# A change to a kernel

A Trainium2 kernel in raw Bass. Each change is traced through the code before it is run; then its result is given, and at the end why.

## The inputs

The reference program's inputs, by name, type and shape:

~~~text
x: float32 [32, 56, 128]
ctx_1024: float32 [32, 1500, 128]
mask_BxS2_bk0: bool [32, 1500]
mask_BxS_ik0: int32 [32, 56]
L0_xattn_Wq: float32 [128, 8]
L0_xattn_bq: float32 [8]
L0_xattn_Wk: float32 [128, 8]
L0_xattn_bk: float32 [8]
L0_xattn_Wv: float32 [128, 8]
L0_xattn_bv: float32 [8]
L0_xattn_Wout: float32 [128, 128]
L0_xattn_bout: float32 [128]
L0_ffn_router_w: float32 [7, 128]
L0_ffn_w_gate: float32 [7, 128, 512]
L0_ffn_w_up: float32 [7, 128, 512]
L0_ffn_w_down: float32 [7, 512, 128]
L0_ffn_sw_gate: float32 [1, 128, 512]
L0_ffn_sw_up: float32 [1, 128, 512]
L0_ffn_sw_down: float32 [1, 512, 128]
L1_xattn_Wq: float32 [128, 1024]
L1_xattn_Wkv: float32 [128, 2048]
L1_xattn_Wout: float32 [1024, 128]
L1_xattn_bout: float32 [128]
L1_ffn_W1: float32 [128, 512]
L1_ffn_b1: float32 [512]
L1_ffn_W2: float32 [512, 128]
L1_ffn_b2: float32 [128]
L2_xattn_Wk1: float32 [16, 128, 8]
L2_xattn_Wv1: float32 [16, 128, 8]
L2_xattn_Wq1: float32 [16, 128, 8]
L2_xattn_Wo1: float32 [128, 128]
L2_xattn_bo1: float32 [128]
L2_xattn_Wk2: float32 [16, 128, 8]
L2_xattn_Wv2: float32 [16, 128, 8]
L2_xattn_Wq2: float32 [16, 128, 8]
L2_xattn_Wo2: float32 [128, 128]
L2_xattn_bo2: float32 [128]
L2_xattn_Wf: float32 [128, 128]
L2_xattn_bf: float32 [128]
L2_xattn_g1: float32 [128]
L2_xattn_b1: float32 [128]
L2_xattn_g2: float32 [128]
L2_xattn_b2: float32 [128]
L2_xattn_g3: float32 [128]
L2_xattn_b3: float32 [128]
L2_ffn_w1: float32 [512, 128]
L2_ffn_conv_w: float32 [512, 1, 3]
L2_ffn_conv_b: float32 [512]
L2_ffn_w2: float32 [128, 512]
L3_xattn_inv_scale_factor: float32 [1, 1]
L3_xattn_ln1_w: float32 [128]
L3_xattn_ln1_b: float32 [128]
L3_xattn_ln2_w: float32 [128]
L3_xattn_ln2_b: float32 [128]
L3_xattn_ln3_w: float32 [128]
L3_xattn_ln3_b: float32 [128]
L3_xattn_ln4_w: float32 [128]
L3_xattn_ln4_b: float32 [128]
L3_ffn_task_ids: int32 [4]
L3_ffn_gw1: float32 [128, 256]
L3_ffn_gb1: float32 [256]
L3_ffn_gw2: float32 [256, 8]
L3_ffn_gb2: float32 [8]
L3_ffn_We1: float32 [8, 128, 256]
L3_ffn_be1: float32 [8, 256]
L3_ffn_We2: float32 [8, 256, 128]
L3_ffn_be2: float32 [8, 128]
L3_ffn_Ws1: float32 [128, 256]
L3_ffn_bs1: float32 [256]
L3_ffn_Ws2: float32 [256, 128]
L3_ffn_bs2: float32 [128]
~~~

## The kernel

This version passes the check below. Parts that the changes do not touch are left out, as marked.

~~~python
from contextlib import ExitStack
import concourse.bass as bass
import concourse.mybir as mybir
import numpy as np
F32 = mybir.dt.float32
BF16 = mybir.dt.bfloat16
I32 = mybir.dt.int32
ALU = mybir.AluOpType
ACT = mybir.ActivationFunctionType
AX = mybir.AxisListType
B = 32
S = 56
# ... lines 13 to 19 left out
HQ = H * S
# ... lines 21 to 23 left out
HALF = HQ // 2
# ... lines 25 to 38 left out
    def ps(self, name, cols=512, dtype=F32, parts=128):
        return self.stack.enter_context(self.nc.psum_tensor(name, [parts, cols], dtype))
    def sem(self, name):
        sem = self.nc.alloc_semaphore(name)
        self.used.append(sem)
        return sem
# ... lines 45 to 50 left out
    def __init__(self, eng, sem, base=0):
        self.eng, self.sem, self.base, self.n = eng, sem, base, 0
# ... lines 53 to 101 left out
def layernorm(nc, c, name, src, dst, eps, gamma=None, beta=None, add_to=None, double=False, twice=False,
# ... lines 103 to 107 left out
    with Space(nc) as sp_:
# ... lines 109 to 122 left out
        with nc.Block() as block:
# ... lines 124 to 136 left out
            def _(act):
                act.wait_ge(offset_ready, 2 * k + 1)
                for g in (0, 1):
                    t0, n = groups[g]
                    for t in range(n):
                        m = act.activation(rows[:, t0 + t, :], x_ps[g][:, t * 128:(t + 1) * 128], ACT.Identity,
                                           bias=offset[:, t0 + t:t0 + t + 1], scale=rstd[:, t0 + t:t0 + t + 1])
                    m.then_inc(first_rows, 1)
                if add_to is None:
                    for g in (0, 1):
# ... lines 147 to 150 left out
                        else:
                            act.activation(dst[:, s], y_ps[g][:, 0:n], ACT.Identity, bias=beta, scale=gamma)
# ... lines 153 to 227 left out
def early_tensors(nc, c, glob, i):
# ... lines 229 to 231 left out
    for k in ("wq", "wk", "wv", "wo"):
# ... lines 233 to 257 left out
        self.sem = nc.alloc_semaphore("early_loaded")
# ... lines 259 to 269 left out
def wait(eng, sem, value):
    if not isinstance(value, int) or value > 0:
        eng.wait_ge(sem, value)
# ... lines 273 to 289 left out
def split_experts(nc, c, name, src, spec):
# ... lines 291 to 298 left out
    with Space(nc) as sp_:
# ... lines 300 to 310 left out
        u_ps = [sp_.ps(f"{name}_u{i}") for i in range(2)]
# ... lines 312 to 314 left out
        def sem(n):
            return sp_.sem(f"{name}_{n}")
# ... lines 317 to 332 left out
        with nc.Block() as block:
            @block.tensor
            def _(pe):
# ... lines 336 to 339 left out
                def up(m):
# ... lines 341 to 346 left out
                    if glu:
                        wait(pe, hid_ready, m - 1)
                        product(u_ps[m % 2], "wu", e, j, x_hi[:, cols(ch)], x_lo[:, cols(ch)])
# ... lines 350 to 369 left out
            def _(act):
# ... lines 371 to 381 left out
                for m in range(ALL):
# ... lines 383 to 392 left out
                    kw = {} if b1 is None else {"bias": b1[:, n:n + 1]}
# ... lines 394 to 412 left out
            def _(dve):
# ... lines 414 to 422 left out
                def hidden(m):
                    dve.wait_ge(act_done, m + 1)
                    wait(dve, down_done, m - RH + 1)
                    dve.tensor_tensor(hid[m % RH][:, :], act_out[m % RA][:, :], u_ps[m % 2][:, 0:CH], ALU.mult
                                      ).then_inc(hid_ready, 1)
                def collect(ch, e, st):
                    y = y_ps[(E * ch + e) % 2][:, 0:CH]
                    bias = b2[:, e:e + 1] if b2 is not None else 0.0
                    dve.wait_ge(down_done, UNITS * ch + HT * (e + 1))
                    if e < EG:
                        dve.wait_ge(gate_ready, EG * ch + e + 1)
                        dst = acc if e == 0 else gated[e % 2]
                        st.link(dve.scalar_tensor_tensor(dst[:, :], y, bias, gate_sb[(EG * ch + e) % 2][:, :], ALU.add, ALU.mult))
                        if e > 0:
                            st.link(dve.tensor_tensor(acc[:, :], acc[:, :], gated[e % 2][:, :], ALU.add))
                    elif e > 0:
                        st.link(dve.scalar_tensor_tensor(acc[:, :], y, bias, acc[:, :], ALU.add, ALU.add))
# ... lines 440 to 442 left out
                    elif e == E - 1:
                        st.link(dve.scalar_tensor_tensor(out, y, bias, out, ALU.add, ALU.add))
# ... lines 445 to 483 left out
def router(nc, c, name, src, spec, gatesT, sel, loaded, on_sync=None):
# ... lines 485 to 489 left out
    with Space(nc) as sp_:
# ... lines 491 to 504 left out
        def sem(n):
            return sp_.sem(f"{name}_{n}")
# ... lines 507 to 512 left out
        with nc.Block() as block:
# ... lines 514 to 557 left out
            def _(act):
                if deep:
                    for n in range(HT * NCH):
                        ch, j = divmod(n, HT)
                        act.wait_ge(up_done, n + 1)
                        act.activation(hid[:, j, ch * CH:(ch + 1) * CH], up_ps[n % 2][:, 0:CH], ACT.Gelu,
                                       bias=gb1[:, j:j + 1]).then_inc(hid_done, 1)
# ... lines 565 to 634 left out
def held_attention(nc, space, i):
    return {
        "ctx": [space.sb(f"L1_ctx{k}", [KP, KT, D]) for k in range(2)],
        "ctx_loaded": [nc.alloc_semaphore(f"L1_ctx_loaded{k}") for k in range(2)],
        "mask": space.sb("L1_mask", [128, B * QT], I32),
        "bias": space.sb("L1_bias", [128, 1]),
        "loaded": nc.alloc_semaphore("L1_held_loaded")}
def load_held(sp, held, i):
# ... lines 643 to 646 left out
    sp.dma_start(held["bias"][:, :], i["L1_bout"]).then_inc(held["loaded"], 16)
# ... lines 648 to 657 left out
def layer1_attention(nc, c, i, held):
    with Space(nc) as sp_:
        left, right = sp_.sb("L1_left", [128, H, D]), sp_.sb("L1_right", [128, H, D])
        w_loaded = [sp_.sem(f"L1_w_loaded{k}") for k in range(2)]
        def weights(sp):
            for k, (l, r) in enumerate((("wqT", "wkT"), ("wvT", "wo"))):
# ... lines 664 to 668 left out
def layer1_ffn(nc, c, i, held):
    layernorm(nc, c, "L1f_ln", c["xT"], c["hT"], 1e-5)
    split_experts(nc, c, "L1f", c["hT"], {"E": 1, "hid": 4, "func": ACT.Relu, "b1": held["b1"], "b2": held["b2"],
# ... lines 672 to 742 left out
    def wait(self, eng, n):
        eng.wait_ge(self.loaded[n % self.R], 64 * (n // self.R + 1))
# ... lines 745 to 747 left out
def paired_head(nc, c, name, ring, q_pad, o_all, mode):
# ... lines 749 to 752 left out
    with Space(nc) as sp_:
# ... lines 754 to 756 left out
        o_sb = sp_.sb(f"{name}_o", [128, D])
        recip = sp_.sb(f"{name}_recip", [128, 1])
        bias = [sp_.sb(f"{name}_bias{r}", [128, 1]) for r in range(2)]
# ... lines 760 to 769 left out
        o_ps = sp_.ps(f"{name}_o_ps")
        q_ps = [s_ps[:, 0:512], s_ps[:, 512:1024], s_ps[:, 1024:1536], pt_ps[0][:, :]]
        def sem(n):
            return sp_.sem(f"{name}_{n}")
# ... lines 774 to 782 left out
        with nc.Block() as block:
# ... lines 784 to 790 left out
            def _(pe):
# ... lines 792 to 825 left out
                def weighted(n, g):
# ... lines 827 to 829 left out
                    for t in range(4 * g, 4 * g + 4):
                        for k in range(2):
                            m = pe.matmul(o_ps[64 * k:64 * k + 64, 0:D + 1], probsT[n % 2][:, t, 64 * k:64 * k + 64],
# ... lines 833 to 836 left out
                def out_turned(n):
                    pe.wait_ge(o_ready, n + 1)
                    pe.transpose(o_ps[:, 256:384], o_sb[:, :], c["ident"][:, :]).then_inc(ot_done, 1)
# ... lines 840 to 863 left out
            def _(act):
# ... lines 865 to 874 left out
                def exps(n):
# ... lines 876 to 879 left out
                    if normed:
                        shift = mode["shift"][:, n:n + 1]
                        act.activation(tmp[:, 0:1], top[:, 3:4], ACT.Identity, bias=shift).then_inc(bias_step, 1)
                        act.wait_ge(bias_step, 2 * n + 1)
                        act.activation(bias[n % 2][:, :], tmp[:, 0:1], ACT.Identity, bias=shift, scale=-1.0
# ... lines 885 to 887 left out
                    for i in range(3):
                        act.activation(probs[n % 2][:, i * 500:(i + 1) * 500], s_ps[:, i * 512:i * 512 + 500], ACT.Exp,
                                       bias=bias[n % 2][:, :], **kw).then_inc(exp_done, 1)
                def output(n):
                    act.wait_ge(ot_done, n + 1)
                    act.copy(o_all[:, 2 * n * S:2 * (n + 1) * S].rearrange("p (k q) -> p k q", k=2),
                             o_ps[:, 256:384].rearrange("p (k q) -> p k q", k=2)[:, :, 0:S]).then_inc(ot_read, 1)
# ... lines 895 to 925 left out
            def _(dve):
# ... lines 927 to 951 left out
                def scales(n):
# ... lines 953 to 957 left out
                    dve.tensor_tensor(bias[n % 2][:, :], tmp[:, 1:2], scale[n % 2][:, :], ALU.mult
# ... lines 959 to 972 left out
                def normalise(n):
                    dve.wait_ge(av_done, n + 1)
                    st.link(dve.reciprocal(recip[:, :], o_ps[:, D:D + 1]))
                    wait(dve, ot_done, n)
                    dve.tensor_scalar(o_sb[:, :], o_ps[:, 0:D], recip[:, :], None, ALU.mult).then_inc(o_ready, 1)
# ... lines 978 to 1111 left out
def layer0_attention(nc, c, i):
    with Space(nc) as sp_:
# ... lines 1114 to 1118 left out
        w = {k: sp_.sb(f"L0x_{k}", s) for k, s in (
            ("wqT", [8, D]), ("wkT", [8, D]), ("bq", [8, 1]), ("bk", [8, 1]), ("bq_wide", [8, 128]), ("g", [128, D]),
            ("kbq", [128, 1]), ("qbk", [128, 2]), ("wvT", [128, D]), ("wo", [128, D]), ("bv", [128, 1]),
# ... lines 1122 to 1125 left out
        def next_loads(sp):
            ring.load(sp, 1)
            for k in ("wvT", "wo", "bv", "bo"):
# ... lines 1129 to 1149 left out
        with Space(nc) as w_:
# ... lines 1151 to 1154 left out
            with nc.Block() as block:
                @block.tensor
                def _(pe):
                    pe.wait_ge(w["out_loaded"], 64)
                    pe.matmul(ps[:, 0:D], w["wvT"][:, :], w["wo"][:, :], start=True, stop=True)
                    pe.matmul(ps1[:, 0:1], w["wo"][:, :], w["bv"][:, :], start=True, stop=True).then_inc(heads_made, 1)
# ... lines 1161 to 1224 left out
def heads_attention(nc, c, name, ctx_dram, src, left, right, w_loaded, scale, held, ct_dram):
# ... lines 1226 to 1240 left out
    ctx, ctx_loaded, bias = held["ctx"], held["ctx_loaded"], held["bias"][:, :]
    with Space(nc) as sp_:
# ... lines 1243 to 1269 left out
        def sem(n):
            return sp_.sem(f"{name}_{n}")
# ... lines 1272 to 1297 left out
        with nc.Block() as block:
# ... lines 1299 to 1435 left out
            def _(act):
# ... lines 1437 to 1449 left out
                def exps(g):
                    at = g % (2 * TILES)
                    act.wait_ge(least_done, g + 1)
                    act.activation(probs[g % RP][:, :], probs[g % RP][:, :], ACT.Exp, bias=least[:, at:at + 1], scale=-1.0,
# ... lines 1454 to 1521 left out
            def _(dve):
                def unit(n):
                    p, s_, kind, k = UNITS[n]
                    if kind == "finish":
                        dve.wait_ge(unit_full, n + 1)
                        dst = c["xT"][:, (p - 1) * 2 * S:p * 2 * S]
                        dve.scalar_tensor_tensor(dst, prep_ps[:, 0:2 * S], bias, dst, ALU.add, ALU.add
# ... lines 1529 to 1670 left out
def narrow_heads_attention(nc, c, name, src, scale, bias, dst, stacks):
# ... lines 1672 to 1702 left out
    for kind, k, f, n in PROLOGUE + [x[1:] for b in range(B + 1) for x in planned(b) if b < B or x[1] == "out"]:
        turn[kind, k, n] = (f, used[f])
        used[f] += 1
    with Space(nc) as sp_:
        wq, wo, own = c[f"{name}_wq"], c[f"{name}_wo"], c[f"{name}_own"]
# ... lines 1708 to 1717 left out
        unit_ps = {"u": sp_.ps(f"{name}_u"), "m0": sp_.ps(f"{name}_m0", 1024), "m1": sp_.ps(f"{name}_m1", 1024)}
        score_ps = [sp_.ps(f"{name}_score{k}") for k in range(2)]
        acc_ps = sp_.ps(f"{name}_acc")
        def sem(n):
            return sp_.sem(f"{name}_{n}")
# ... lines 1723 to 1728 left out
        acc_read, heads_ready, dve_step = sem("acc_read"), sem("heads_ready"), sem("dve_step")
# ... lines 1730 to 1739 left out
        with nc.Block() as block:
# ... lines 1741 to 1746 left out
            def _(pe):
                def unit(kind, k, n):
# ... lines 1749 to 1768 left out
                    else:
                        pe.wait_ge(heads_ready, n + 1)
                        m = pe.matmul(ps[:, 0:S], wo[:, :], heads[:, :], start=True, stop=True)
# ... lines 1772 to 1835 left out
            def _(act):
                def unit(kind, k, n):
# ... lines 1838 to 1846 left out
                    else:
                        act.activation(dst[:, n * S:(n + 1) * S], ps[:, 0:S], ACT.Relu, bias=bias).then_inc(free[f], 1)
# ... lines 1849 to 1903 left out
                    if b + 2 < B:
                        pool.wait_ge(sum_step, STEPS * b + sum_steps(0))
                        spread(b + 2)
                        pool.wait_ge(q_step, 2 * (b + 2) + 2)
                    for j in (1, 2, 3):
                        add(b, j)
            @block.vector
            def _(dve):
                def unit(kind, k, n):
                    f, u = turn[kind, k, n]
                    ps = unit_ps[f]
                    if kind == "max":
                        dve.wait_ge(full[f], u + 1)
                        p = parts(k)[0][0]
                        v = ps[0:PW, :].rearrange("p (i n) -> p i n", i=2)[:, :, 0:TK]
                        if k == MAXU - 1:
                            dve.tensor_reduce(max3[n % 2][:, p, 1:2], v[:, 0, :], AX.X, ALU.max).then_inc(free[f], 1)
                        elif k % 3 < 2:
                            dve.tensor_reduce(max3[n % 2][:, p, 0:1], v, AX.XY, ALU.max).then_inc(free[f], 1)
                        else:
                            dve.tensor_reduce(max3[n % 2][:, p:p + 2, 1], v, AX.X, ALU.max).then_inc(free[f], 1)
                        if k == MAXU - 1:
                            dve.wait_ge(free[f], u + 1)
                            dve.tensor_reduce(negmax[:, 96:R], max3[n % 2][:, :, :], AX.X, ALU.max,
                                              negate=True).then_inc(negmax_ready, 1)
                    elif kind == "negmax":
                        dve.wait_ge(full[f], u + 1)
                        dve.tensor_tensor(
                            q_top[n % RK][96:R, :].rearrange("r (p c) -> r p c", p=P),
                            ps[96:R, 0:PW].rearrange("r (o c) -> r o c", o=1).broadcast_to([P, P, PW]),
                            delta[96:R, :].rearrange("r (p o) -> r p o", o=1).broadcast_to([P, P, PW]), ALU.mult
                        ).then_inc(free[f], 1)
                st = Steps(dve, dve_step)
                def own_heads(b):
                    dve.wait_ge(av_done, KT * (b + 1))
                    acc = acc_ps[:, 0:2 * GW].rearrange("r (x h s) -> r x h s", x=2, h=4)
                    st.link(dve.tensor_scalar(pair[:, :, :], acc[:, :, 0, :], own[:, 0:1], None, ALU.mult))
                    for h in (1, 2):
                        st.link(dve.scalar_tensor_tensor(pair[:, :, :], acc[:, :, h, :], own[:, h:h + 1], pair[:, :, :],
                                                         ALU.mult, ALU.add))
                    dve.scalar_tensor_tensor(pair[:, :, :], acc[:, :, 3, :], own[:, 3:4], pair[:, :, :],
                                             ALU.mult, ALU.add).then_inc(acc_read, 1)
                def divide(b):
                    dve.wait_ge(acc_read, b + 1)
                    st.link(dve.reciprocal(recip[:, :], pair[:, 1, :]))
                    wait(dve, full["u"], turn["out", 0, b - 1][1] + 1 if b else 0)
                    dve.tensor_tensor(heads[:, :], pair[:, 0, :], recip[:, :], ALU.mult).then_inc(heads_ready, 1)
                dve.memset(negmax[:, :], 0.0)
                dve.memset(v_one[:, :], 1.0)
                dve.tensor_copy(delta[96:R, :], c["ident"][96:R, 96:R]).then_inc(consts_ready, 1)
                dve.wait_ge(consts_ready, 1)
                stacks["one_rows"](dve, 0).then_inc(ones_ready, 1)
                for kind, k, f, n in PROLOGUE:
                    unit(kind, k, n)
                for b in range(B):
                    for s in range(3 * KT):
                        if s == 2 and b > 0:
                            own_heads(b - 1)
                        if s == 6 and b > 0:
                            divide(b - 1)
                        for s_, kind, k, f, n in planned(b):
                            if s_ == s:
                                unit(kind, k, n)
                own_heads(B - 1)
                divide(B - 1)
def self_attention(nc, c, name, src, scale, bias, causal, a_all, ct, ct_loaded, load_ct, k_dram, v_dram, stored):
    J, G, GW = H // 2, H // 4, 4 * S
    with Space(nc) as sp_:
        wq, wk, wv, wo = [c[f"{name}_w{k}"] for k in "qkvo"]
        own, cw, own4 = c[f"{name}_own"], c[f"{name}_cw"], c["L2b_own"]
        q_all, k_all = sp_.sb(f"{name}_qall", [128, T]), sp_.sb(f"{name}_kall", [128, T])
        v_all = sp_.sb(f"{name}_vall", [S, B, D])
        q_own = [sp_.sb(f"{name}_qown{k}", [128, HQ]) for k in range(2)]
        v_one = sp_.sb(f"{name}_vone", [S, 32])
        p_sb = [sp_.sb(f"{name}_p{k}", [2 * S, J, S]) for k in range(2)]
        top = sp_.sb(f"{name}_top", [2 * S, J])
        pT = [sp_.sb(f"{name}_pT{k}", [S, HQ]) for k in range(2)]
        pair = sp_.sb(f"{name}_pair", [128, 2, S])
        recip = sp_.sb(f"{name}_recip", [128, S])
        attnT = sp_.sb(f"{name}_attnT", [128, 2 * S])
# ... lines 1984 to 1991 stand in the diff
        RC = len(ct)
        TK = KEYS // 3
        cw_hi, cw_lo = sp_.sb(f"{name}_cwhi", [128, 2, D], BF16), sp_.sb(f"{name}_cwlo", [128, 2, D], BF16)
        k_out = [sp_.sb(f"{name}_kout{k}", [128, 2, KEYS], BF16) for k in range(2)]
        v_out = [sp_.sb(f"{name}_vout{k}", [KP, KT * D]) for k in range(2)]
        def sem(n):
            return sp_.sem(f"{name}_{n}")
        proj_done, q_read, kv_read = sem("proj_done"), sem("q_read"), sem("kv_read")
        q_ready, ones_ready = sem("q_ready"), sem("ones_ready")
        s_done, masked, top_done, shifted, exp_done = [
            sem(n) for n in ("s_done", "masked", "top_done", "shifted", "exp_done")]
        t_done, t_read, a_done, a_read, heads_ready, dve_step = [
# ... lines 2004 to 2016 stand in the diff
        def key_part(j, b, w):
            return k_out[b % 2][:, w, j * TK:(j + 1) * TK]
        PROJ = [("q", n) for n in range(NCH)] + [("k", n) for n in range(NCH)] + [("v", n) for n in range(B // 4)]
        def pairs(body):
            for p in range(B // 2):
                body(p, p == 0, p == B // 2 - 1)
        with nc.Block() as block:
            @block.sync
            def _(sp):
                for b in range(B):
                    sp.wait_ge(*freed(b, UNITS.index(("keys", 2))))
                    sp.dma_start(k_dram[b], k_out[b % 2][:, :, :]).then_inc(k_stored[b % 2], 16)
                    sp.wait_ge(*freed(b, UNITS.index(("values", 2))))
                    for p0, p1 in ((0, 112), (112, KP)):
                        sp.dma_start(v_dram[b, p0:p1], v_out[b % 2][p0:p1, :]).then_inc(v_stored[b % 2], 16)
                    if b + RC < B:
                        load_ct(sp, b + RC)
            @block.tensor
            def _(pe):
                def project(u, kind, n):
                    ps = proj_ps[u % 4]
                    if u >= 4:
                        pe.wait_ge(q_read, min(NCH, u - 3))
                        wait(pe, kv_read, u - 3 - NCH)
                    if kind == "v":
                        for t in range(4):
                            b = 4 * n + t
                            m = pe.matmul(ps[0:S, t * D:(t + 1) * D], src[:, b * S:(b + 1) * S], wv[:, :],
                                          start=True, stop=True)
                    else:
                        m = pe.matmul(ps[:, 0:CH], (wq if kind == "q" else wk)[:, :], src[:, n * CH:(n + 1) * CH],
                                      start=True, stop=True)
                    m.then_inc(proj_done, 1)
                def prepare(b, u):
                    kind, j, f, n = place(b, u)
                    t_hi, t_lo = ct[b % RC][:, 0, :, 0:KP], ct[b % RC][:, 1, :, 0:KP]
                    if u == 0:
                        pe.wait_ge(ct_loaded[b % RC], 16 * (b // RC + 1))
                    wait(pe, u_free[f], n)
                    if kind == "keys":
                        ps, third = u_ps[f][:, 0:TK].rearrange("d (t p) -> d t p", t=4), slice(4 * j, 4 * j + 4)
                        pe.matmul(ps, cw_hi[:, 0, :], t_hi[:, third, :], start=True, stop=False)
                        pe.matmul(ps, cw_hi[:, 0, :], t_lo[:, third, :], start=False, stop=False)
                        m = pe.matmul(ps, cw_lo[:, 0, :], t_hi[:, third, :], start=False, stop=True)
                    else:
                        for t in range(4):
                            ps, tile = u_ps[f][0:KP, t * D:(t + 1) * D], 4 * j + t
                            pe.matmul(ps, t_hi[:, tile, :], cw_hi[:, 1, :], start=True, stop=False)
                            pe.matmul(ps, t_hi[:, tile, :], cw_lo[:, 1, :], start=False, stop=False)
                            m = pe.matmul(ps, t_lo[:, tile, :], cw_hi[:, 1, :], start=False, stop=True)
                    m.then_inc(u_full[f], 1)
                def scores(b, k, half):
                    if half == 0:
                        pe.wait_ge(q_ready, b + 1)
                        wait(pe, masked, b - 1)
                    for j in range(4 * half, 4 * half + 4):
                        m = pe.matmul(s_ps[k][0:2 * S, j * S:(j + 1) * S], q_own[k][:, j * 2 * S:(j + 1) * 2 * S],
                                      k_all[:, b * S:(b + 1) * S], start=True, stop=True)
                    if half == 1:
                        m.then_inc(s_done, 1)
                def turned(b, k, half):
                    pe.wait_ge(exp_done, b + 1)
                    wait(pe, t_read, 2 * (b - 1) + half + 1)
                    for j in range(4):
                        m = pe.transpose(t_ps[half][0:S, j * 2 * S:(j + 1) * 2 * S], p_sb[k][:, 4 * half + j, :],
                                         c["ident"][0:2 * S, 0:2 * S])
                    m.then_inc(t_done, 1)
                def weighted(b, k):
                    pe.wait_ge(t_read, 2 * b + 2)
                    wait(pe, a_read, b)
                    for g in range(G):
                        pe.matmul(a_ps[32 * g:32 * g + 32, 0:GW], v_all[:, b, 32 * g:32 * g + 32],
                                  pT[k][:, g * GW:(g + 1) * GW], start=True, stop=True,
                                  skip_group_check=True, tile_position=(0, 32 * g))
                    for g in range(G):
                        m = pe.matmul(a_ps[32 * g:32 * g + 32, GW:2 * GW], v_one[:, :],
                                      pT[k][:, g * GW:(g + 1) * GW], start=True, stop=True,
                                      skip_group_check=True, tile_position=(0, 32 * g))
                    m.then_inc(a_done, 1)
# ... lines 2096 to 2102 stand in the diff
                        ahead = not (last and k == 1)
                        if not last:
                            scores(b + 2, k, 0)
                        prepare(b, 0)
                        if not last:
                            scores(b + 2, k, 1)
                        if k == 0 and not first:
                            output(p - 1)
                        prepare(b, 1)
                        if ahead:
                            turned(b + 1, 1 - k, 0)
                            turned(b + 1, 1 - k, 1)
                        prepare(b, 2)
                        weighted(b, k)
                        prepare(b, 3)
                        prepare(b, 4)
                        prepare(b, 5)
                c["early"].all_loaded(pe)
                for u, (kind, n) in enumerate(PROJ):
                    project(u, kind, n)
                pe.wait_ge(kv_read, len(PROJ) - NCH)
                pe.wait_ge(cw_split, 2)
                pe.wait_ge(ones_ready, 1)
                for k in range(2):
                    scores(k, k, 0)
                    scores(k, k, 1)
                turned(0, 0, 0)
                turned(0, 0, 1)
                pairs(body)
                output(B // 2 - 1)
            @block.scalar
            def _(act):
                def exps(b, k):
                    act.wait_ge(shifted, b + 1)
                    act.activation(p_sb[k][:, :, :], p_sb[k][:, :, :], ACT.Exp).then_inc(exp_done, 1)
                def prepared(b, u):
                    kind, j, f, n = place(b, u)
                    act.wait_ge(u_full[f], n + 1)
                    if j == 0 and kind == "keys":
                        wait(act, k_stored[b % 2], 16 * (b // 2))
                    if j == 0 and kind == "values":
                        wait(act, v_stored[b % 2], 32 * (b // 2))
                    if kind == "keys":
                        act.copy(key_part(j, b, 0), u_ps[f][:, 0:TK]).then_inc(hi_done, 1)
                    else:
                        act.copy(v_out[b % 2][:, j * 4 * D:(j + 1) * 4 * D], u_ps[f][0:KP, 0:4 * D]).then_inc(u_free[f], 1)
                def read_turned(b, k, half):
                    if half == 0:
                        wait(act, a_done, b - 1)
                    act.wait_ge(t_done, 2 * b + half + 1)
# ... lines 2153 to 2159 stand in the diff
                        ahead = not (last and k == 1)
                        prepared(b, 0)
                        if k == 0 and not first:
                            relu(p - 1)
                        prepared(b, 1)
                        if ahead:
                            read_turned(b + 1, 1 - k, 0)
                            read_turned(b + 1, 1 - k, 1)
                        if not last:
                            exps(b + 2, k)
                        prepared(b, 2)
                        prepared(b, 3)
                        prepared(b, 4)
                        prepared(b, 5)
                c["early"].all_loaded(act)
                act.copy(cw_hi[:, :, :], cw[:, :, :]).then_inc(cw_split, 1)
                for u, (kind, n) in enumerate(PROJ):
                    if kind == "q":
                        act.wait_ge(proj_done, u + 1)
                        act.activation(q_all[:, n * CH:(n + 1) * CH], proj_ps[u % 4][:, 0:CH], ACT.Copy, scale=scale
                                       ).then_inc(q_read, 1)
                exps(0, 0)
                exps(1, 1)
                read_turned(0, 0, 0)
                read_turned(0, 0, 1)
                pairs(body)
                relu(B // 2 - 1)
            @block.gpsimd
            def _(pool):
                def queries(b, k):
                    wait(pool, s_done, b - 1)
                    pool.tensor_tensor(q_own[k][:, :].rearrange("r (h s) -> r h s", h=H),
                                       q_all[:, b * S:(b + 1) * S].rearrange("r (o s) -> r o s", o=1).broadcast_to([128, H, S]),
                                       own[:, :].rearrange("r (h o) -> r h o", o=1).broadcast_to([128, H, S]),
                                       ALU.mult).then_inc(q_ready, 1)
                c["early"].all_loaded(pool)
                pool.wait_ge(q_read, NCH)
                queries(0, 0)
                queries(1, 1)
                for b in range(2, B):
                    queries(b, b % 2)
            @block.vector
            def _(dve):
                def softmax(b, k):
                    dve.wait_ge(s_done, b + 1)
                    wait(dve, t_done, 2 * (b - 1))
                    dve.tensor_tensor(p_sb[k][:, :, :], s_ps[k][0:2 * S, 0:HALF].rearrange("p (j k) -> p j k", j=J),
                                      causal[:, :].rearrange("p (o k) -> p o k", o=1).broadcast_to([2 * S, J, S]),
                                      ALU.add).then_inc(masked, 1)
                    dve.wait_ge(masked, b + 1)
                    dve.tensor_reduce(top[:, :], p_sb[k][:, :, :], AX.X, ALU.max).then_inc(top_done, 1)
                    dve.wait_ge(top_done, b + 1)
                    dve.tensor_tensor(p_sb[k][:, :, :], p_sb[k][:, :, :],
                                      top[:, :].rearrange("p (j o) -> p j o", o=1).broadcast_to([2 * S, J, S]),
                                      ALU.subtract).then_inc(shifted, 1)
                st = Steps(dve, dve_step)
                def own_heads(b):
                    dve.wait_ge(a_done, b + 1)
                    acc = a_ps[:, 0:2 * GW].rearrange("r (x h s) -> r x h s", x=2, h=4)
                    st.link(dve.tensor_scalar(pair[:, :, :], acc[:, :, 0, :], own4[:, 0:1], None, ALU.mult))
                    for h in (1, 2):
                        st.link(dve.scalar_tensor_tensor(pair[:, :, :], acc[:, :, h, :], own4[:, h:h + 1], pair[:, :, :],
                                                         ALU.mult, ALU.add))
                    dve.scalar_tensor_tensor(pair[:, :, :], acc[:, :, 3, :], own4[:, 3:4], pair[:, :, :],
                                             ALU.mult, ALU.add).then_inc(a_read, 1)
                def divide(b, k):
                    dve.wait_ge(a_read, b + 1)
                    st.link(dve.reciprocal(recip[:, :], pair[:, 1, :]))
                    if k == 0:
                        wait(dve, o_done, b // 2)
                    dve.tensor_tensor(attnT[:, k * S:(k + 1) * S], pair[:, 0, :], recip[:, :], ALU.mult
                                      ).then_inc(heads_ready, 1)
                def add(p):
                    dve.wait_ge(relu_done, p + 1)
                    dve.tensor_tensor(a_all[:, 2 * p * S:2 * (p + 1) * S], out[:, :], src[:, 2 * p * S:2 * (p + 1) * S], ALU.add
                                      ).then_inc(o_read, 1)
                def rest(b, u):
                    kind, j, f, n = place(b, u)
                    dve.wait_ge(hi_done, 3 * b + j + 1)
                    dve.tensor_tensor(key_part(j, b, 1), u_ps[f][:, 0:TK], key_part(j, b, 0), ALU.subtract
                                      ).then_inc(u_free[f], 1)
                def body(p, first, last):
                    for k in range(2):
                        b = 2 * p + k
                        rest(b, 0)
                        if not last:
                            softmax(b + 2, k)
                        if k == 0 and not first:
                            add(p - 1)
                        rest(b, 2)
                        own_heads(b)
                        rest(b, 4)
                        divide(b, k)
                dve.wait_ge(cw_split, 1)
                dve.tensor_tensor(cw_lo[:, :, :], cw[:, :, :], cw_hi[:, :, :], ALU.subtract).then_inc(cw_split, 1)
                dve.memset(v_one[:, :], 1.0).then_inc(ones_ready, 1)
                for u, (kind, n) in enumerate(PROJ):
                    if kind == "k":
                        dve.wait_ge(proj_done, u + 1)
                        dve.tensor_copy(k_all[:, n * CH:(n + 1) * CH], proj_ps[u % 4][:, 0:CH]).then_inc(kv_read, 1)
                    elif kind == "v":
                        dve.wait_ge(proj_done, u + 1)
                        dve.tensor_copy(v_all[:, 4 * n:4 * n + 4, :],
                                        proj_ps[u % 4][0:S, :].rearrange("s (t d) -> s t d", t=4)).then_inc(kv_read, 1)
                softmax(0, 0)
                softmax(1, 1)
                pairs(body)
                add(B // 2 - 1)
def layer2_attention(nc, c, i):
    with Space(nc) as sp_:
        cT = sp_.sb("L2_cT", [128, T])
        k_dram = nc.dram_tensor("L2_keys", [B, 128, 2, KEYS], BF16, kind="Internal").ap()
        v_dram = nc.dram_tensor("L2_values", [B, KP, KT * D], F32, kind="Internal").ap()
        col = {k: c[f"L2x_{k}"] for k in ("bo1", "bo2", "bf", "g1", "b1", "g2", "b2", "g3", "b3")}
        stored = {k: [sp_.sem(f"L2a_{k}_stored{n}") for n in range(2)] for k in "kv"}
        with Space(nc) as ct_space:
            RC = 3
            ct = [ct_space.sb(f"L2a_ct{k}", [128, 2, KT, 128], BF16) for k in range(RC)]
            ct_loaded = [sp_.sem(f"L2a_ct_loaded{k}") for k in range(RC)]
            def load_ct(sp, b):
                sp.dma_start(ct[b % RC][:, :, :, :].rearrange("d w t p -> d w (t p)"), c["ct_dram"][b]
                             ).then_inc(ct_loaded[b % RC], 16)
            def first_ct(sp):
                for b in range(RC):
                    load_ct(sp, b)
            layernorm(nc, c, "L2x_ln", c["xT"], c["hT"], 1e-5, on_sync=first_ct)
            self_attention(nc, c, "L2a", c["hT"], float(S) ** -0.5, col["bo1"][:, :], c["causal"], cT,
                           ct, ct_loaded, load_ct, k_dram, v_dram, stored)
        with Space(nc) as k_space:
            stacks = key_stacks(k_space, "L2b", k_dram, v_dram)
            def first_stacks(sp):
                for k in range(2):
                    sp.wait_ge(stored["k"][k], 16 * (B // 2))
                    sp.wait_ge(stored["v"][k], 32 * (B // 2))
                for b in range(2):
                    stacks["load"](sp, b)
            rows_made = k_space.sem("L2b_rows_made")
            def one_rows(pool):
                for k in range(1, stacks["RK"]):
                    stacks["one_rows"](pool, k).then_inc(rows_made, 1)
                    pool.wait_ge(rows_made, k)
# ... lines 2301 to 2320 left out
def layer2_ffn(nc, c, on_sync, on_pool):
# ... lines 2322 to 2327 left out
    with Space(nc) as sp_:
# ... lines 2329 to 2356 left out
        def sem(n):
            return sp_.sem(f"{name}_{n}")
# ... lines 2359 to 2378 left out
        with nc.Block() as block:
# ... lines 2380 to 2460 left out
            def _(act):
                def silu(m):
# ... lines 2463 to 2465 left out
                    act.activation(hid[ch % 2][j][:, :], conv_ps[m % 2][:, 0:CH], ACT.Silu, bias=cb[:, j:j + 1]
# ... lines 2467 to 2477 left out
                for g in (0, 1):
                    t0, n = groups[g]
                    for t in range(n):
                        ins = act.activation(rows[:, t0 + t, :], x_ps[g][:, t * 128:(t + 1) * 128], ACT.Identity,
                                             bias=offset[:, t0 + t:t0 + t + 1], scale=rstd[:, t0 + t:t0 + t + 1])
# ... lines 2483 to 2743 left out
~~~

## The check

Each version is built for the chip and then run in the instruction-level simulator with its race detector on. The run must end, and the outputs must be finite and agree with the reference within bounds. A version can fail by a data race, a semaphore race, a deadlock, NaN or inf, wrong values, a read of memory that it has not written, or a refusal by the build. The simulator fills memory that was never written with NaN and refuses most reads of bytes that still belong to an earlier tile.

## Change 1, to the kernel above

~~~diff
--- before.py
+++ after.py
@@ -1984,8 +1984,10 @@
         out = sp_.sb(f"{name}_out", [128, 2 * S])
         s_ps = [sp_.ps(f"{name}_s{k}") for k in range(2)]
         t_ps = [sp_.ps(f"{name}_t{k}") for k in range(2)]
-        a_ps, o_ps = sp_.ps(f"{name}_a"), sp_.ps(f"{name}_o")
-        u_ps = [sp_.ps(f"{name}_u{k}") for k in range(2)]
+        a_ps = sp_.ps(f"{name}_a")
+        o_part = [t_ps[k][:, HALF:HALF + S] for k in range(2)]
+        RU = 3
+        u_ps = [sp_.ps(f"{name}_u{k}") for k in range(RU)]
         proj_ps = [s_ps[0], s_ps[1], t_ps[0], t_ps[1]]
         UNITS = [("keys", 0), ("values", 0), ("keys", 1), ("values", 1), ("keys", 2), ("values", 2)]
         NU = len(UNITS)
@@ -2004,13 +2006,13 @@
             sem(n) for n in ("t_done", "t_read", "a_done", "a_read", "heads_ready", "dve_step")]
         o_done, relu_done, o_read = [sem(n) for n in ("o_done", "relu_done", "o_read")]
         cw_split = sem("cw_split")
-        u_full, u_free = [sem(f"u_full{k}") for k in range(2)], [sem(f"u_free{k}") for k in range(2)]
+        u_full, u_free = [sem(f"u_full{k}") for k in range(RU)], [sem(f"u_free{k}") for k in range(RU)]
         hi_done = sem("hi_done")
         k_stored, v_stored = stored["k"], stored["v"]
         def place(b, u):
             kind, j = UNITS[u]
             n = NU * b + u
-            return kind, j, n % 2, n // 2
+            return kind, j, n % RU, n // RU
         def freed(b, u):
             _, _, f, n = place(b, u)
             return u_free[f], n + 1
@@ -2096,7 +2098,9 @@
                 def output(p):
                     pe.wait_ge(heads_ready, 2 * p + 2)
                     wait(pe, relu_done, p)
-                    pe.matmul(o_ps[:, 0:2 * S], wo[:, :], attnT[:, :], start=True, stop=True).then_inc(o_done, 1)
+                    for k in range(2):
+                        m = pe.matmul(o_part[k], wo[:, :], attnT[:, k * S:(k + 1) * S], start=True, stop=True)
+                    m.then_inc(o_done, 1)
                 def body(p, first, last):
                     for k in range(2):
                         b = 2 * p + k
@@ -2153,7 +2157,8 @@
                     act.copy(pT[k][:, half * HALF:(half + 1) * HALF], t_ps[half][0:S, 0:HALF]).then_inc(t_read, 1)
                 def relu(p):
                     act.wait_ge(o_done, p + 1)
-                    act.activation(out[:, :], o_ps[:, 0:2 * S], ACT.Relu, bias=bias).then_inc(relu_done, 1)
+                    act.activation(out[:, 0:S], o_part[0], ACT.Relu, bias=bias)
+                    act.activation(out[:, S:2 * S], o_part[1], ACT.Relu, bias=bias).then_inc(relu_done, 1)
                 def body(p, first, last):
                     for k in range(2):
                         b = 2 * p + k
~~~

### Trace

1. The diff, hunk by hunk.
- Hunk 1: removes PSUM tensor `o_ps`; adds `o_part[k] = t_ps[k][:, HALF:HALF + S]`; `u_ps` grows from 2 to `RU = 3` banks.
- Hunk 2: `u_full` and `u_free` grow to 3 semaphores each; `place` returns `n % RU, n // RU`.
- Hunk 3: `output` becomes two matmuls, into `o_part[0]` and `o_part[1]`; the second increments `o_done`.
- Hunk 4: `relu` becomes two activations reading `o_part[0]` and `o_part[1]`; the second increments `relu_done`.

2. Space and shapes. Banks: `s_ps` 2, `t_ps` 2, `a_ps` 1, `u_ps` 3, total 8, the same as 2+2+1+1+2 before. `scores` covers j = 0..7 and J = H // 2, so H = 16, HQ = 896, HALF = 448. `o_part` covers columns 448..503 of 512, on 128 partitions, in fp32. The transposes write columns 0..447 (4 × 112) on partitions 0..55, so their bytes are disjoint from `o_part`, but the banks are shared. Both new matmuls have `start=True, stop=True` and write all 128 × 56 elements before `relu` reads them. No accumulation group is open in `t_ps` at that time, so clearing the written-bits costs nothing. The operands are legal: a matmul into PSUM, and ScalarE reading PSUM.

3. The three-slot ring. NU = 6, n = 6b + u, f = u % 3, use = 2b + u // 3.
- b = 0: u = 0..5 gives f = 0,1,2,0,1,2 and uses 0,0,0,1,1,1.
- b = 15: uses 30,30,30,31,31,31. b = 31: uses 62 and 63.
- Keys (u = 0,2,4) use f = 0,2,1 and are freed by VectorE `rest`. Values (u = 1,3,5) use f = 1,0,2 and are freed by ScalarE `prepared`.

Before the change each `u_free[f]` had a single incrementing engine; now two engines alternate on each. Can a wait be met by the wrong increment? The increment for use m+1 follows the read of use m+1. That read follows `u_full[f] >= m+2` (for `rest`, through `hi_done`), and that follows PE's `wait(pe, u_free[f], n)` with n = m+1. The increments on one slot form a chain, so each value has one source.

4. The Sync waits. `freed(b, 4)` gives `u_free[1] >= 2b+2`, raised by `rest(b, 4)`, VectorE's last write of `k_out` for b. `freed(b, 5)` gives `u_free[2] >= 2b+2`, raised by ScalarE's last `v_out` copy. Are the earlier parts complete? `rest(b, 0)` raises `u_free[0]` and `rest(b, 2)` raises `u_free[2]`, neither of which is the semaphore awaited for keys.
- `rest(b, 4)` waits on `hi_done >= 3b+3`, from `prepared(b, 4)`, after PE `prepare(b, 4)`. PE earlier waited in `prepare(b, 3)` on `u_free[0] >= 2b+1`, so `rest(b, 0)` is covered.
- `rest(b, 2)` precedes `own_heads(b)`, and `own_heads` uses `st.link`, whose lines are left out. The two `rest` calls write disjoint thirds on one in-order queue, so the exposure is a DMA read after a later VectorE completion. This is possible at most.
- For values, PE's wait for u = 4 covers u = 1 (`u_free[1] >= 2b+1`). Unit u = 3 rests on ScalarE order ahead of u = 5, again possible at most.
- `load_ct(sp, b + RC)` follows `u_free[2] >= 2b+2`, hence the last matmul that reads `ct` for b.

5. The shared banks, PE side. For k = 0, p ≥ 1, b = 2p, PE issues: `scores`, `prepare(b, 0)`, `scores`, `output(p - 1)`, `prepare(b, 1)`, `turned(b + 1, 1, 0)`, `turned(b + 1, 1, 1)` (the last pair has no `scores`). Does `output(p - 1)` collide with an earlier reader of `t_ps`? The last such reader is `read_turned(b, ..)`, which brings `t_read` to 2b+2. PE's last wait on `t_read` was `weighted(b - 1)`, for 2b only. `output` also waits on `heads_ready >= 2p`, from `divide(b - 1)`, which follows `rest(b - 1, 4)` and `hi_done >= 3(b-1)+3`. That value is raised by `prepared(b - 1, 4)`, which ScalarE issues after `read_turned(b, ..)` with waits between. The chain through `hi_done` puts that reader ahead in ScalarE's FIFO, and this side does not show a certain fault.

6. The shared banks, ScalarE side. ScalarE for the same trip issues: `prepared(b, 0)`, `relu(p - 1)`, `prepared(b, 1)`, `read_turned(b + 1, ..)`. `relu(p - 1)` waits on `o_done >= p` and then reads banks `t_ps[0]` and `t_ps[1]` on partitions 0..127. What holds PE's next write into those banks? Take p = 1, b = 2.
- `prepare(2, 1)`: n = 13, f = 1, waits on `u_free[1] >= 4`, raised by `rest(1, 4)`, which was complete before `heads_ready >= 2`.
- `turned(3, 1, 0)`: `pe.wait_ge(exp_done, b + 1)` is 4, from `exps(3, 1)`, issued in trip b = 1, before `relu(0)`.
- `wait(pe, t_read, 2 * (b - 1) + half + 1)` is 5, and then 6, from `read_turned(2, ..)` in trip b = 1, also before `relu(0)`.
- `relu_done` is awaited by PE only in `output`, where `wait(pe, relu_done, p)` covers the previous pair.

So all waits of `turned(3, ..)` are met by events older than `relu(0)`. The transposes write `t_ps[0]` and `t_ps[1]` on partitions 0..55 (quadrants 0 and 1) with nothing ordering them against `relu(0)`, which reads those quadrants of the same banks. The same holds for p = 8 (b = 16, `turned(17)` waits for 18, 33 and 34) and p = 15 (b = 30, `turned(31)`). The Trainium skill, page "PSUM — Partial Sum Buffer", states that a TensorE write and a ScalarE read in one bank and quadrant collide even at disjoint columns, and that guards go by bank and quadrant, not by address. The timing overlaps too: `relu(0)` starts at `o_done`, while PE has only the twelve matmuls of `prepare(2, 1)` before the transposes. The missing order is a bank conflict.

7. Remaining places.
- `out`: the second activation carries `relu_done`, and the first relies on ScalarE's FIFO queue before `add` reads it. One line at the head of `relu`, for `o_read`, is not printed in the hunk; the hunk shows the same waits before and after.
- `o_done` on the second matmul covers the first, since matmuls complete in program order, as the same page states.
- `relu(15)` after the loop has no later transposes.
- Deadlock: the deeper ring only relaxes PE's waits. `prepare(b, 3)` needs `rest(b, 0)`, `prepare(b, 4)` needs `prepared(b, 1)` and `prepare(b, 5)` needs `rest(b, 2)`, and all are issued early enough on their queues.

8. Weighing. The build has 8 banks and legal operands, and the semaphore counts of steps 3 and 4 agree. The missing order of step 6 exists on every schedule, first between `relu(0)` and `turned(3, 1, 0)` in bank `t_ps[0]`. It ranks above the possible exposures of steps 4, 5 and 7. The bytes are disjoint, so a pass would need a detector that judges PSUM by byte. The forecast is a data race in the form of a PSUM bank conflict.

Verdict before the run: it fails with a data race (chance of passing: 12 in 100).

### Result

The version failed with a data race.

~~~text
PsumBankConflict: PSUM bank conflict (core 0): Activation READ(L2a_t0) and the earlier PE WRITE(L2a_t0) both use PSUM bank 2, partitions 0-31, and nothing orders them: the earlier instruction is PE instruction #17367 and engine Activation is only synchronized with PE instructions through #17351.
Prior Instruction I-30707 :  PE Matmult out=[dt.float32@L2a_t0_set+336:[[512, 56], [1, 112]]] in=[dt.float32@ident_set:[[128, 112], [1, 112]], dt.float32@L2a_p1_set+168:[[448, 112], [1, 56]]] start_tensor_calc=True stop_tensor_calc=True is_transpose=True tile_size=(128, 64) tile_position=(0, 0)  update:S[L2a_t_done]++1
Current Instruction I-33283 : ACT Activation wait:S[L2a_o_done]>=1 out=[dt.float32@L2a_out_set:[[112, 128], [1, 56]]] in=[dt.float32@L2a_t0_set+448:[[512, 128], [1, 56]], dt.float32@L2x_bo1_set:[[1, 128], [1, 1]], 1, 0] func=ActivationFunctionType.Relu 
~~~

## Trying a fix

Step 6 found it: PE #17367 is the fourth transpose of `turned(3, 1, 0)`, the Activation is `relu(0)`'s first read, and #17351, from `o_done>=1`, precedes that transpose. A `relu_done` wait in `turned` serves both halves and banks.

~~~diff
--- before.py
+++ after.py
@@ -2079,4 +2079,5 @@
                 def turned(b, k, half):
                     pe.wait_ge(exp_done, b + 1)
+                    wait(pe, relu_done, (b - 1) // 2)
                     wait(pe, t_read, 2 * (b - 1) + half + 1)
                     for j in range(4):
~~~

`turned(3)` now waits for `relu_done >= 1` and `turned(31)` for 15; b below 3 needs no wait. `output(p - 1)` and `prepare(b, 1)` are issued earlier on PE, so no cycle shows. The next `relu_done` increment follows PE's later `output`. The remaining risk is that `output` meets earlier `read_turned` reads through chains such as `hi_done` and `heads_ready`, without a wait of its own on `t_read`; the first such write passed. A fault hidden in the three-slot ring is less likely. Chance of passing: 88 in 100.

The patched version failed with a data race.

~~~text
RaceCondition: Single-core race (core 0)
WRITE(L2a_pair) without proper synchronization with prior op READ(L2a_pair) which is DVE instruction #2726, but this WRITE is only synchronized with DVE instructions through #2725.
Prior Instruction I-34925 : DVE TensorTensor wait:S[L2a_o_done]>=15 out=[dt.float32@L2a_attnT_set:[[112, 128], [1, 56]]] in=[dt.float32@L2a_pair_set:[[112, 128], [1, 56]], dt.float32@L2a_recip_set:[[56, 128], [1, 56]]] op=AluOpType.mult  update:S[L2a_heads_ready]++1
[cut]
~~~

### A second try, on top of the first

The bank conflict is gone, and a fault that it hid shows. The message is cut before the current instruction. Its prior one, DVE #2726 waiting for `o_done>=15`, is the final multiply of `divide(30, 0)`, which reads `pair`; the next printed write is `own_heads(31)`'s `tensor_scalar`. The last pair has no `softmax` there, and k = 1 has no `add`. With two slots, `prepare(31, 2)` waited for `rest(31, 0)`, after that multiply, and `weighted(31)` carried this to DVE through `a_done`. With `n % RU`, `prepare(31, 2)` waits for `prepared(30, 5)`, and `prepare(31, 3)`, which waits for `rest(31, 0)`, follows `weighted(31)`. `own_heads` must itself wait for the previous `heads_ready`, which also covers the reuse of `recip`.

~~~diff
--- before.py
+++ after.py
@@ -2222,4 +2222,5 @@
                 def own_heads(b):
                     dve.wait_ge(a_done, b + 1)
+                    wait(dve, heads_ready, b)
                     acc = a_ps[:, 0:2 * GW].rearrange("r (x h s) -> r x h s", x=2, h=4)
                     st.link(dve.tensor_scalar(pair[:, :, :], acc[:, :, 0, :], own4[:, 0:1], None, ALU.mult))
~~~

`own_heads(b)` now waits for `heads_ready >= b`; `divide(b - 1)`, earlier on the same queue, brings exactly that count, so no cycle arises. The next increment is `divide(b)`, after the wait, so PE's waits for `2p + 2` keep their meaning. All reuse of `pair` and `recip` no longer leans on the ring's depth. What remains is another order that two slots supplied by chance; the other printed buffers have waits of their own. Chance of passing: 87 in 100.

The patched version passed the check.

The pass confirms both waits: the first patched run shows that `relu_done` ends the bank conflict but falls short alone, and `heads_ready` closes the second fault. Neither is surplus; the three slots stay, but the transposes no longer overlap `relu`. The patched version was not run on a chip. False in the last forecast: "the other printed buffers have waits of their own". No printed line waits on `o_read` for `out`, which rests on VectorE's order through `heads_ready` and `o_done`.

## Why change 1 failed

Before the change `relu` read `o_ps`, a bank that no transpose wrote, so no wait between them was needed. The rule that decides comes from the Trainium skill, page "PSUM — Partial Sum Buffer": two engines on one bank and quadrant need a semaphore between them, even at disjoint columns. A chip would be harmed if the two overlap: error status 1004 and wrong reads (not run).

The second fault has a rule of its own, as the detector applies it: a write by VectorE to a buffer that an earlier VectorE instruction reads needs a wait that covers that read, directly or through a chain, or an explicit drain. No run here shows whether a chip would be harmed by this fault.

The trace in hindsight. Step 6 decided it and named the reported pair; its values 4, 5, 6 and twelve matmuls recount correctly.

Step 7 is false in "One line at the head of `relu`, for `o_read`, is not printed in the hunk". The hunk prints all of `relu`; no printed line waits on `o_read`. `out` is guarded by the chain `o_done`, `heads_ready >= 2 * p + 2`, `divide(2p + 1)`, which follows `add(p - 1)` on VectorE.

Step 4 could not follow the left-out `st.link`. The orders that it doubted at the Sync waits stand unchanged in the patched version, so the checker accepts them. The same holds for step 5: `output` there has no new wait on `t_read`, and the chain through `hi_done` and `heads_ready` was enough for the check. The first result settles step 8's doubt: the detector judges by bank and quadrant.

The trace did not examine `pair`. Its step 7 took the deeper ring as only relaxing PE's waits and asked about deadlock alone, not about which orders those waits had supplied.

To carry over. When a change packs a PSUM output into spare columns of a bank that another tensor uses, check that semaphores, directly or through a chain, order every two accesses to one bank and quadrant that come from different engines, reads as well as writes. Here that means each `relu` read against both the previous and the next transpose, and each `output` write against the `read_turned` reads before and after it. When a change deepens a ring, check which other buffers the shallower ring's waits had kept in order.
